# A change to a kernel

A Trainium2 kernel in raw Bass. Each change is traced through the code before it is run; then its result is given, and at the end why.

## The inputs

The reference program's inputs, by name, type and shape:

~~~text
x: float32 [128, 64, 768]
adj: bool [128, 64, 64]
L0_gnn_Wq: float32 [768, 768]
L0_gnn_bq: float32 [768]
L0_gnn_Wk: float32 [768, 768]
L0_gnn_bk: float32 [768]
L0_gnn_Wv: float32 [768, 768]
L0_gnn_bv: float32 [768]
L0_gnn_Wf: float32 [768, 768]
L0_gnn_bf: float32 [768]
L1_gnn_W: float32 [12, 768, 64]
L1_gnn_b: float32 [64]
L1_gnn_w_src: float32 [12, 64, 1]
L1_gnn_w_dst: float32 [12, 64, 1]
L1_gnn_H_w: float32 [768, 768]
L1_gnn_H_b: float32 [768]
~~~

## The kernel

This version passes the check below. Parts that the changes do not touch are left out, as marked.

~~~python
from contextlib import ExitStack
import concourse.bass as bass
import numpy as np
from concourse import mybir
F32 = mybir.dt.float32
F16 = mybir.dt.float16
BF16 = mybir.dt.bfloat16
U32 = mybir.dt.uint32
U8 = mybir.dt.uint8
ALU = mybir.AluOpType
ACT = mybir.ActivationFunctionType
AX_X = mybir.AxisListType.X
AX_XY = mybir.AxisListType.XY
MAX_OVER_PARTITIONS = bass.bass_isa.ReduceOp.max
P = 128
T = 2
# ... lines 17 to 20 left out
DMA = 16
HN = 1024.0
W_TOP = 2.0 ** 13
HV = 2.0 ** -19
# ... lines 25 to 27 left out
WQ, WK, WV, WF, WL, WG = range(6)
BY_LARGEST = (WV, WL)
def after(eng, sem, count):
    if not isinstance(count, int) or count > 0:
        eng.wait_ge(sem, count)
def after_alone(eng, passed, sem, count):
    if isinstance(count, int):
        return after(eng, sem, count)
    count = eng.snap(count)
    eng.wait_ge(passed, 1)
    eng.wait_ge(sem, count)
def build_two_layer_gnn(nc, x, adj, wq, bq, wk, bk, wv, bv, wf, bf, wl, b1, w_src, w_dst, wg, bg, out):
    G, N, C = x.shape
    KT = C // P
    H0, H1 = C // 128, w_src.shape[0]
    E1 = C // H1
    PARTS1 = 3 * H1
    GROUPS = G * N // (P * T)
# ... lines 46 to 50 left out
    with ExitStack() as ctx:
        def sb(name, shape, dt=F32):
            return ctx.enter_context(nc.sbuf_tensor(name, shape, dt))
        def sem(name):
            return ctx.enter_context(nc.semaphore(name))
        pair_att = [ctx.enter_context(nc.psum_tensor(f"pair_att{t}", [P, 1024], F32)) for t in range(2)]
        pair_prj = [ctx.enter_context(nc.psum_tensor(f"pair_prj{t}", [P, 1024], F32)) for t in range(2)]
# ... lines 58 to 61 left out
        bg_row = sb("bg_row", [P, C])
        src_row = sb("src_row", [P, C])
        dst_row = sb("dst_row", [P, C])
# ... lines 65 to 67 left out
        ident = sb("ident", [P, P])
# ... lines 69 to 80 left out
        minus_half = sb("minus_half", [P, T])
# ... lines 82 to 86 left out
        w_undo = sb("w_undo", [P, 8])
# ... lines 88 to 91 left out
        bn_out = [sb(f"bn_out{n}", [P, T, 2, 6]) for n in range(2)]
# ... lines 93 to 96 left out
        keep_rstd = sb("keep_rstd", [P, T])
        keep_shift = sb("keep_shift", [P, T])
# ... lines 99 to 101 left out
        src_dst = sb("src_dst", [P, T, 2, H1])
# ... lines 103 to 106 left out
        def units(first, n):
            return arena[:, first * C:(first + n) * C]
# ... lines 109 to 113 left out
        h1v_hi, h1v_lo = split(0, "p (t c) -> p t c", t=T)
        gate = tiles(2)
        s1, s2, s3 = units(4, 1), units(5, 1), units(6, 1)
        pt1_hi, pt1_lo = split(7, "p (a n) -> p a n", a=H1)
        ht1_hi, ht1_lo = split(9, "p (k n) -> p k n", k=KT)
        keep = tiles(11)
        rows = tiles(13)
        x1 = tiles(15)
# ... lines 122 to 125 left out
        pt0 = units(21, 2).rearrange("p (t h n) -> p t h n", t=T, h=H0)
        p0_place = sb("p0_place", [P, (T * H0 + 2) * N])
        p0 = p0_place[:, N:N + C].rearrange("p (h n) -> p h n", h=T * H0)
        p1_place = sb("p1_place", [P, (T * (H1 + 1) + 1) * N])
# ... lines 130 to 139 stand in the diff
        const_loaded = sem("const_loaded")
        columns_loaded = sem("columns_loaded")
# ... lines 142 to 144 left out
        eye_made = sem("eye_made")
# ... lines 146 to 152 left out
        rows_loaded = sem("rows_loaded")
# ... lines 154 to 158 left out
        bn_done = [sem(f"bn_done{n}") for n in range(2)]
# ... lines 160 to 193 left out
        x1_ready = sem("x1_ready")
        kept = sem("kept")
        h_psum = sem("h_psum")
        h_hi_ready = sem("h_hi_ready")
        th_ready = sem("th_ready")
        h_ready = sem("h_ready")
        src_prod = sem("src_prod")
        dst_prod = sem("dst_prod")
        src_ready = sem("src_ready")
        dst_ready = sem("dst_ready")
# ... lines 204 to 212 left out
        g_psum = sem("g_psum")
        g_ready = sem("g_ready")
        gate_ready = sem("gate_ready")
# ... lines 216 to 221 left out
        exp1_ready = sem("exp1_ready")
# ... lines 223 to 226 left out
        pt1_psum = sem("pt1_psum")
        pt1_hi_ready = sem("pt1_hi_ready")
        pt1_ready = sem("pt1_ready")
        o_psum = sem("o_psum")
        o_norm = sem("o_norm")
        o_biased = sem("o_biased")
        o_min = sem("o_min")
        h_again = sem("h_again")
        o_exp = sem("o_exp")
# ... lines 236 to 238 left out
        summed = sem("summed")
        y_ready = sem("y_ready")
        block = ctx.enter_context(nc.Block())
        def columns(half):
            return slice(half * (C // 2), (half + 1) * (C // 2))
        def diagonal(pair, g):
            v = pair.rearrange("p (w n) -> p w n", n=P)
            return v[N * g:N * g + N, 1 - g:7 - g, N * g:N * g + N]
# ... lines 247 to 302 left out
        def _(pe):
            def weight(m, k, part):
                return (w_hi, w_lo)[part][:, m, k, :]
            def project_rows(m, lhs, t, pair, done):
                for lo, hi in ((0, 512), (512, C)):
                    for k in range(KT):
                        for n, (a, b) in enumerate(((0, 0), (0, 1), (1, 0))):
                            mm = nc.tensor.matmul(pair[:, lo:hi], lhs(a, k), weight(m, k, b)[:, lo:hi],
                                                  start=(k == 0 and n == 0), stop=(k == KT - 1 and n == 2))
                mm.then_inc(done, 1)
            def project_columns(m, half, pair, done):
                for c in range(3):
                    o = (3 * half + c) * P
                    for k in range(KT):
                        for n, (a, b) in enumerate(((0, 0), (0, 1), (1, 0))):
                            mm = nc.tensor.matmul(pair[:, c * 256:(c + 1) * 256], weight(m, k, a)[:, o:o + P],
                                                  (ht0_hi, ht0_lo)[b][:, k, :],
                                                  start=(k == 0 and n == 0), stop=(k == KT - 1 and n == 2))
                mm.then_inc(done, 1)
            def transpose_rows(t, done):
# ... lines 323 to 335 stand in the diff
                    parts = ((pt1_hi, h1v_hi), (pt1_hi, h1v_lo), (pt1_lo, h1v_hi))
                    for n, (pt, hv) in enumerate(parts):
                        mm = nc.tensor.matmul(pair_att[t][:, c], pt[:, a, :], hv[:, t, c], start=(n == 0), stop=(n == 2))
                mm.then_inc(o_psum, 1)
            pe.wait_ge(eye_made, 2)
            for t in range(T):
                pe.wait_ge(rows0_ready, t + 1)
                transpose_rows(t, t0_psum)
            def one(i, now, mid, last, nxt):
# ... lines 345 to 351 stand in the diff
                        pe.wait_ge(v_ready, 2 * i + t + 1)
                    project_rows(WL, lambda a, k: (ht1_hi, ht1_lo)[a][:, k, t * P:(t + 1) * P], t,
                                 pair_prj[t], h_psum)
                if now:
                    if first:
                        pe.wait_ge(weight_ready, 2 * WQ + 1)
# ... lines 358 to 360 left out
                if last:
                    pe.wait_ge(exp1_ready, 2 * p + 1)
# ... lines 363 to 365 left out
                if now:
                    if first:
                        pe.wait_ge(weight_ready, 2 * WQ + 2)
# ... lines 369 to 374 left out
                if last:
                    pe.wait_ge(h_ready, 2 * p + 2)
                    pe.wait_ge(pt1_ready, 4 * p + 2)
                    attend1(0)
                if now:
                    if first:
# ... lines 381 to 387 stand in the diff
                    transpose_p1(1, 1)
                if now:
                    if first:
# ... lines 391 to 404 left out
                if now:
                    pe.wait_ge(k_ready, 2 * i + 2)
                    for t in range(T):
# ... lines 408 to 413 left out
                        for h in range(H0):
                            mm = nc.tensor.matmul(pair_att[t][:, h * P:(h + 1) * P], qt[:, h, t * P:(t + 1) * P],
# ... lines 416 to 436 left out
                for t in range(T):
# ... lines 438 to 444 left out
                    if now:
                        pe.wait_ge(v_ready, 2 * i + t + 1)
                        pe.wait_ge(pt0_ready, 2 * i + t + 1)
                        for h in range(H0):
                            mm = nc.tensor.matmul(pair_att[t][:, h * P:(h + 1) * P], vals[:, t, h * P:(h + 1) * P],
# ... lines 450 to 464 left out
                if mid:
# ... lines 466 to 477 left out
                    for t in range(T):
                        pe.wait_ge(logit_lhs_ready, 2 * j + t + 1)
                        pe.wait_ge(logit_rhs_ready, 2 * j + t + 1)
                        for lo, hi in ((0, 512), (512, C)):
                            mm = nc.tensor.matmul(pair_att[t][:, lo:hi], logit_lhs[0:3 * PARTS1, t, :],
# ... lines 483 to 496 left out
        def _(dve):
            made = [0]
            def scale(ins):
# ... lines 500 to 502 left out
            def col(tensor, n):
                return tensor[:, n:n + 1]
# ... lines 505 to 507 left out
            def largest(m, half):
                dve.wait_ge(weight_loaded[m][half], DMA)
                nc.vector.tensor_reduce(w_top[:, m, half:half + 1], staging[m][:, :, columns(half)], AX_XY, ALU.max,
                                        apply_absolute_value=True).then_inc(weight_top[m], 1)
            def scale_weight(m):
                dve.wait_ge(weight_all, m + 1)
                scale(nc.vector.tensor_tensor(col(w_pow, m), w_all[:, m, 0:1], w_all[:, m, 1:2],
                                              ALU.max if m in BY_LARGEST else ALU.add))
                power_of_two(col(w_pow, m), col(w_pow, m))
                scale(nc.vector.reciprocal(col(w_rec, m), col(w_pow, m)))
                nc.vector.tensor_scalar(col(w_scale, m), col(w_rec, m), W_TOP, None, ALU.mult).then_inc(weight_scaled, 1)
                undo = 1.0 / W_TOP if m == WF else 1.0 / (W_TOP * HN)
                scale(nc.vector.tensor_scalar(col(w_undo, m), col(w_pow, m), undo, None, ALU.mult))
                if m == WV:
                    dve.wait_ge(const_loaded, 6 * DMA)
                    scale(nc.vector.tensor_reduce(col(w_pow, 6), bv_row[:], AX_X, ALU.max, apply_absolute_value=True))
                    power_of_two(col(w_pow, 6), col(w_pow, 6))
                    scale(nc.vector.tensor_scalar(col(v_bound, 0), col(w_pow, 6), 2.0, None, ALU.mult))
                    scale(nc.vector.scalar_tensor_tensor(col(v_bound, 0), col(w_pow, WV), 2048.0, col(v_bound, 0),
                                                         ALU.mult, ALU.add))
                    power_of_two(col(v_bound, 1), col(v_bound, 0))
                    scale(nc.vector.reciprocal(col(v_bound, 2), col(v_bound, 1)))
                    scale(nc.vector.tensor_scalar(col(v_bound, 2), col(v_bound, 2), V_TOP, None, ALU.mult))
                    scale(nc.vector.tensor_scalar(bv_row[:], bv_row[:], col(v_bound, 2), None, ALU.mult))
                    scale(nc.vector.tensor_tensor(col(w_undo, WV), col(w_undo, WV), col(v_bound, 2), ALU.mult))
                if m == WF:
                    scale(nc.vector.tensor_scalar(col(v_bound, 3), col(v_bound, 1), 1.0 / V_TOP, None, ALU.mult))
                    scale(nc.vector.tensor_tensor(col(w_undo, WF), col(w_undo, WF), col(v_bound, 3), ALU.mult))
                if m == WL:
                    scale(nc.vector.tensor_scalar(col(w_undo, 7), col(w_undo, WL), 1.0 / HV, None, ALU.mult))
            def low_weight(m, half):
                dve.wait_ge(weight_hi, 2 * m + half + 1)
# ... lines 540 to 551 stand in the diff
                dve.wait_ge(mean_done[n], g + 1)
                nc.vector.tensor_scalar(var_eps[n][:], mean_var[n][:, :, 1], EPS, 1.0 / (HN * HN), ALU.add, ALU.mult)\
                    .then_inc(var_ready[n], 1)
                dve.wait_ge(rstd_ready[n], g + 1)
                nc.vector.scalar_tensor_tensor(shift[n][:], mean_var[n][:, :, 0], -1.0, rstd[n][:],
                                               ALU.mult, ALU.mult).then_inc(shift_ready[n], 1)
            def low_part_transposed(t, g, hi_t, lo_t, hi_ready, ready):
                dve.wait_ge(hi_ready, 2 * g + t + 1)
                nc.vector.tensor_tensor(lo_t[:, :, t * P:(t + 1) * P],
                                        pair_prj[t][:, 0:C].rearrange("p (k n) -> p k n", k=KT),
                                        hi_t[:, :, t * P:(t + 1) * P], ALU.subtract).then_inc(ready, 1)
            def biased_columns(half, pair, dst, bias, m, ready):
                nc.vector.scalar_tensor_tensor(
# ... lines 565 to 577 stand in the diff
                dve.wait_ge(exp1_ready, n)
                nc.vector.tensor_reduce(sum1[:, t, :], p1[:, t], AX_X, ALU.add).then_inc(sum1_ready, 1)
                dve.wait_ge(sum1_ready, n)
                nc.vector.reciprocal(rinv1[:, t, :], sum1[:, t, :]).then_inc(rinv1_ready, 1)
                dve.wait_ge(rinv1_ready, n)
                nc.vector.tensor_scalar(rinv1[:, t, :], rinv1[:, t, :], col(w_undo, 7), None, ALU.mult)\
                    .then_inc(rinv1_scaled, 1)
            def heads1(ap):
                return ap.rearrange("p (a n) -> p a n", a=H1)
            def output_first(t, p):
                s1, s2, s3 = scratch(t, p)
                dve.wait_ge(rinv1_scaled, 2 * p + t + 1)
                dve.wait_ge(o_psum, 2 * p + t + 1)
                nc.vector.tensor_tensor(heads1(s1), heads1(pair_att[t][:, 0:C]),
                                        rinv1[:, t, :].unsqueeze(2).broadcast_to([P, H1, E1]), ALU.mult)\
                    .then_inc(o_norm, 1)
            def output_min(t, p):
                s1, s2, s3 = scratch(t, p)
                dve.wait_ge(o_biased, 2 * p + t + 1)
                nc.vector.tensor_scalar(s2, s1, 0.0, None, ALU.min).then_inc(o_min, 1)
            def output_last(t, p):
                s1, s2, s3 = scratch(t, p)
                n = 2 * p + t + 1
                dve.wait_ge(o_exp, n)
                nc.vector.scalar_tensor_tensor(s1, s2, -1.0, s1, ALU.add, ALU.max).then_inc(elu_ready, 1)
                dve.wait_ge(elu_ready, n)
                dve.wait_ge(h_again, n)
                nc.vector.tensor_tensor(s2, s1, s3, ALU.subtract).then_inc(diff_ready, 1)
                dve.wait_ge(diff_ready, n)
                dve.wait_ge(gate_ready, n)
                nc.vector.scalar_tensor_tensor(s2, gate[:, t, :], 1.0, s2, ALU.add, ALU.mult).then_inc(gated, 1)
                dve.wait_ge(gated, n)
                nc.vector.scalar_tensor_tensor(keep[:, t, :], s2, 0.5, keep[:, t, :], ALU.mult, ALU.add)\
                    .then_inc(summed, 1)
            dve.wait_ge(eye_made, 1)
            nc.vector.tensor_copy(ident_bf[:], ident[:]).then_inc(rows_marked, 1)
            nc.vector.tensor_reduce(of_head[:], ident[:, 0:3 * PARTS1].rearrange("p (q a) -> p a q", a=H1), AX_X,
                                    ALU.add).then_inc(rows_marked, 1)
            nc.vector.tensor_reduce(of_graph[:], ident[:, PARTS1:3 * PARTS1].rearrange("p (g q) -> p g q", g=2), AX_X,
                                    ALU.add).then_inc(rows_marked, 1)
# ... lines 618 to 621 left out
            nc.vector.tensor_copy(logit_lhs[:].rearrange("p t (g n) -> p t g n", g=2),
                                  of_graph[:].unsqueeze(1).unsqueeze(3).broadcast_to([P, T, 2, N]))\
                .then_inc(rows_marked, 1)
# ... lines 625 to 634 stand in the diff
            largest(WV, 1)
            low_weight(WK, 0)
            dve.wait_ge(columns_loaded, 2 * DMA)
            def one(i, now, mid, last, nxt):
# ... lines 639 to 645 stand in the diff
                    dve.wait_ge(q_psum, 2 * i + 1)
                    biased_columns(0, pair_prj[0], qt, bq_col, WQ, q_ready)
                if isinstance(i, int) and i == 1:
# ... lines 649 to 656 left out
                if now:
                    dve.wait_ge(q_psum, 2 * i + 2)
                    biased_columns(1, pair_prj[1], qt, bq_col, WQ, q_ready)
                if first:
                    low_weight(WV, 0)
                if tail:
                    low_part_transposed(0, j, ht1_hi, ht1_lo, ht1_hi_ready, ht1_ready)
# ... lines 664 to 691 stand in the diff
                if last:
# ... lines 693 to 698 stand in the diff
                    dve.wait_ge(adj_loaded, DMA * (i + 1))
                    nc.vector.tensor_scalar(bias0[:], adj_u8[:], -1.0, NEG_L0, ALU.add, ALU.mult).then_inc(bias0_made, 1)
# ... lines 701 to 712 left out
                    nc.vector.tensor_reduce(max0[:], p0, AX_X, ALU.max).then_inc(max0_ready, 1)
                    dve.wait_ge(max0_ready, i + 1)
# ... lines 715 to 720 stand in the diff
                                                   ALU.mult, ALU.add).then_inc(v_ready, 1)
                    dve.wait_ge(exp0_ready, i + 1)
                    nc.vector.tensor_reduce(sum0[:], p0, AX_X, ALU.add).then_inc(sum0_ready, 1)
                    dve.wait_ge(sum0_ready, i + 1)
                    nc.vector.reciprocal(rinv0[:], sum0[:]).then_inc(rinv0_ready, 1)
                    dve.wait_ge(rinv0_ready, i + 1)
                    nc.vector.tensor_tensor(p0, p0, rinv0[:].unsqueeze(2).broadcast_to(wide), ALU.mult)\
# ... lines 728 to 753 stand in the diff
                        low_part_transposed(t, i + 1, ht0_hi, ht0_lo, ht0_hi_ready, ht0_ready)
                if now:
# ... lines 756 to 760 left out
                if first:
                    largest(WL, 0)
                    largest(WL, 1)
                def keep_x1(t):
                    dve.wait_ge(bf_added, 2 * i + t + 1)
# ... lines 766 to 771 stand in the diff
                    part = parts[:].rearrange("p t s (k a) -> p (t s) k a", k=3)
                    dve.wait_ge(src_ready, 2 * j + 2)
                    dve.wait_ge(dst_ready, 2 * j + 2)
                    nc.vector.tensor_copy(part[:, :, 0, :], whole).then_inc(part1_ready, 1)
                    dve.wait_ge(part1_ready, j + 1)
                    nc.vector.tensor_tensor(left, whole, part[:, :, 0, :], ALU.subtract).then_inc(rest_ready, 1)
# ... lines 778 to 782 left out
                def spread_over_heads(t):
                    dve.wait_ge(rhs_psum, 2 * j + t + 1)
                    rows_of = slice(0, 3 * PARTS1)
                    nc.vector.tensor_tensor(
                        logit_rhs[t].rearrange("p (a n) -> p a n", a=H1),
                        pair_att[t][rows_of, 512:512 + N].unsqueeze(1).broadcast_to([3 * PARTS1, H1, N]),
                        of_head[rows_of, :].unsqueeze(2).broadcast_to([3 * PARTS1, H1, N]), ALU.mult)\
                        .then_inc(logit_rhs_ready, 1)
                def mask_and_shift(t):
# ... lines 792 to 796 left out
                    nc.vector.copy_predicated(p1[:, t], not_adj[:, t, :].unsqueeze(1).broadcast_to([P, H1, N]),
                                              neg_l1[:].unsqueeze(2).broadcast_to([P, H1, N])).then_inc(masked1, 1)
                    dve.wait_ge(masked1, n)
                    nc.vector.tensor_reduce(max1[:, t, :], p1[:, t], AX_X, ALU.max).then_inc(max1_ready, 1)
                    dve.wait_ge(max1_ready, n)
                    nc.vector.tensor_tensor(p1[:, t], p1[:, t], max1[:, t, :].unsqueeze(2).broadcast_to([P, H1, N]),
                                            ALU.subtract).then_inc(shifted1, 1)
# ... lines 804 to 826 stand in the diff
                if now:
                    after(dve, masked1, 2 * j + 2)
                    nc.vector.tensor_scalar(not_adj[:], adj_u8[:], -1.0, 1.0, ALU.mult, ALU.add)\
# ... lines 830 to 836 left out
        def _(act):
            def magnitudes(m, half):
                act.wait_ge(weight_loaded[m][half], DMA)
                nc.scalar.activation(w_hi[:, m, :, columns(half)], staging[m][:, :, columns(half)], ACT.Abs,
                                     accum_out=w_top[:, m, half:half + 1]).then_inc(weight_top[m], 1)
            def high_weight(m, half):
                act.wait_ge(weight_scaled, m + 1)
                nc.scalar.activation(w_hi[:, m, :, columns(half)], staging[m][:, :, columns(half)], ACT.Copy,
                                     scale=w_scale[:, m:m + 1]).then_inc(weight_hi, 1)
            def normalise(n, src, ready):
                for t in range(T):
                    nc.scalar.activation(rows[:, t, :], src[:, t, :], ACT.Relu, bias=shift[n][:, t:t + 1],
                                         scale=rstd[n][:, t:t + 1]).then_inc(ready, 1)
            def high_part_transposed(t, g, psum, hi_t, hi_ready):
                act.wait_ge(psum, 2 * g + t + 1)
# ... lines 852 to 885 stand in the diff
                for half in range(2):
                    high_weight(m, half)
# ... lines 888 to 891 left out
            def one(i, now, mid, last, nxt):
                j, p = i - 1, i - 2
                first = isinstance(i, int) and i == 0
                tail, final = mid and not now, last and not mid
# ... lines 896 to 900 left out
                if mid:
                    act.wait_ge(shift_ready[1], j + 1)
                    act.wait_ge(t0_psum, 2 * i + 2 if now else 2 * GROUPS)
                    normalise(1, x1, rows1_ready)
                if last and not tail:
                    pt1_high(0, 0, p)
# ... lines 907 to 915 stand in the diff
                    for t in range(T):
                        high_part_transposed(t, j, t1_psum, ht1_hi, ht1_hi_ready)
                if tail:
# ... lines 919 to 925 stand in the diff
                    nc.scalar.activation(p0, p0, ACT.Exp).then_inc(exp0_ready, 1)
                if now:
# ... lines 928 to 930 left out
                if nxt:
                    act.wait_ge(shift_ready[0], i + 2)
                    normalise(0, rows, rows0_ready)
                def h_high(t):
                    act.wait_ge(h_psum, 2 * j + t + 1)
# ... lines 936 to 946 stand in the diff
                    for g in range(2):
                        r = slice(N * g, N * g + N)
                        pt = nc.scalar.activation(pt0[r, t, :, r], diagonal(pair_att[t][:], g), ACT.Copy)
                    pt.then_inc(pt0_ready, 1)
# ... lines 951 to 956 stand in the diff
                    probabilities_transposed(0)
                if mid:
# ... lines 959 to 964 left out
                if now:
                    for t in range(T):
                        act.wait_ge(ct_psum, 2 * i + t + 1)
                        nc.scalar.activation(ct_hi[:, t].rearrange("p k n -> p (k n)"), pair_att[t][:, 0:C], ACT.Copy)\
                            .then_inc(ct_hi_ready, 1)
                if first:
# ... lines 971 to 983 stand in the diff
                            .then_inc(logit_lhs_ready, 1)
                    for t in range(T):
# ... lines 986 to 993 stand in the diff
                if first:
                    for m in (WL, WG):
# ... lines 996 to 999 left out
        def _(pool):
            nc.gpsimd.memset(ident[:], 0.0).then_inc(eye_cleared, 1)
            pool.wait_ge(eye_cleared, 1)
            nc.gpsimd.affine_select(out=ident[:], in_=ident[:], compare_op=ALU.not_equal, fill=1.0, base=0,
                                    pattern=[[-1, P]], channel_multiplier=1).then_inc(eye_made, 1)
            nc.gpsimd.memset(in_graph[:], 0.0).then_inc(eye_cleared, 1)
            nc.gpsimd.memset(neg_l1[:], NEG_L1).then_inc(const_made, 1)
            nc.gpsimd.memset(minus_half[:], -0.5).then_inc(const_made, 1)
# ... lines 1008 to 1010 left out
            for g in range(2):
                pool.wait_ge(const_made, 4 + g)
                nc.gpsimd.memset(in_graph[N * g:N * g + N, g:g + 1], 1.0).then_inc(const_made, 1)
            pool.wait_ge(const_made, 6)
            nc.gpsimd.memset(p0_place[:], 0.0).then_inc(eye_cleared, 1)
            nc.gpsimd.memset(p1_place[:], 0.0).then_inc(eye_cleared, 1)
            pool.wait_ge(eye_made, 1)
            nc.gpsimd.tensor_tensor(node_eye[:], ident[:, 0:N], ident[:, N:P], ALU.add).then_inc(eye_made, 1)
# ... lines 1019 to 1023 left out
            def power(n, g):
                pool.wait_ge(var_ready[n], g + 1)
                nc.gpsimd.tensor_tensor(rstd[n][:], var_eps[n][:], minus_half[:], ALU.pow).then_inc(rstd_ready[n], 1)
            power(0, 0)
            for m in (WQ, WK, WV, WF):
                top_weight(m)
            pool.wait_ge(eye_made, 2)
            pool.wait_ge(const_loaded, 6 * DMA)
# ... lines 1032 to 1044 stand in the diff
                    nc.gpsimd.tensor_tensor(o, o, b1_row[:].unsqueeze(1).broadcast_to([P, H1, E1]), ALU.add)\
                        .then_inc(o_biased, 1)
                def add_h(t):
                    pool.wait_ge(summed, 2 * p + t + 1)
                    nc.gpsimd.tensor_tensor(keep[:, t, :], keep[:, t, :], scratch(t, p)[2], ALU.add)\
                        .then_inc(y_ready, 1)
                def keep_copy():
                    after(pool, out_stored, 2 * DMA * j)
                    after(pool, rows1_ready, 2 * j + 2)
                    both = to_true[:].broadcast_to([P, T])
# ... lines 1055 to 1064 stand in the diff
                        add_bias(t)
                        add_h(t)
                if mid and not tail:
# ... lines 1068 to 1084 stand in the diff
                        nc.gpsimd.tensor_tensor(x1[:, t, :], x1[:, t, :], bf_row[:], ALU.add).then_inc(bf_added, 1)
                if mid:
                    pool.wait_ge(parts_ready, j + 1)
                    shape = [P, T, 2, PARTS1]
                    nc.gpsimd.tensor_tensor(
                        dst_terms[:, :, PARTS1:].rearrange("p t (g q) -> p t g q", g=2),
                        parts[:, :, 1, :].unsqueeze(2).broadcast_to(shape),
                        in_graph[:].unsqueeze(1).unsqueeze(3).broadcast_to(shape), ALU.mult)\
# ... lines 1093 to 1098 stand in the diff
            steps(pool, one)
_INS = ['x', 'adj', 'L0_gnn_Wq', 'L0_gnn_bq', 'L0_gnn_Wk', 'L0_gnn_bk', 'L0_gnn_Wv', 'L0_gnn_bv', 'L0_gnn_Wf',
        'L0_gnn_bf', 'L1_gnn_W', 'L1_gnn_b', 'L1_gnn_w_src', 'L1_gnn_w_dst', 'L1_gnn_H_w', 'L1_gnn_H_b']
def kernel(**inputs):
# ... lines 1103 to 1107 left out
    heads, features, width = arrays['L1_gnn_W'].shape
# ... lines 1109 to 1117 left out
~~~

## The check

Each version is built for the chip and then run in the instruction-level simulator with its race detector on. The run must end, and the outputs must be finite and agree with the reference within bounds. A version can fail by a data race, a semaphore race, a deadlock, NaN or inf, wrong values, a read of memory that it has not written, or a refusal by the build. The simulator fills memory that was never written with NaN and refuses most reads of bytes that still belong to an earlier tile.

## Change 1, to the kernel above

~~~diff
--- before.py
+++ after.py
@@ -130,10 +130,14 @@
         p1 = p1_place[:, N:].rearrange("p (t a n) -> p t a n", t=T, a=H1 + 1)[:, :, 0:H1, :]
         vals = p1_place[:, 0:T * C].rearrange("p (t c) -> p t c", t=T)
         late_hi, late_lo = [w[:, WL:WG + 1].rearrange("p m k n -> p (m k n)").bitcast(F32) for w in (w_hi, w_lo)]
-        def is_last_tile(t, g):
-            return isinstance(g, int) and g == GROUPS - 1 and t == T - 1
+        def is_late(t, g):
+            return isinstance(g, int) and g >= GROUPS - 2 and t == T - 1
         def scratch(t, g):
-            return (units(13, 1), units(14, 1), units(15, 1)) if is_last_tile(t, g) else (s1, s2, s3)
+            return (units(17, 1), units(18, 1), units(19, 1)) if is_late(t, g) else (s1, s2, s3)
+        def tanh_scratch(t, g):
+            if isinstance(g, int) and g == GROUPS - 1:
+                return ((units(20, 1), units(13, 1), units(14, 1)), (units(21, 1), units(22, 1), s3))[t]
+            return s1, s2, s3
         logit_rhs = [s.bitcast(BF16)[0:3 * PARTS1, 0:C] for s in (s2, s3)]
         staging = [s.rearrange("p (k n) -> p k n", k=KT)
                    for s in (units(0, 6), units(6, 6), late_hi, late_lo, units(0, 6), units(6, 6))]
@@ -323,13 +327,13 @@
                 for k in range(KT):
                     mm = nc.tensor.transpose(pair_prj[t][:, k * P:(k + 1) * P], rows[:, t, k * P:(k + 1) * P], ident[:])
                 mm.then_inc(done, 1)
-            def transpose_windows(pair, place, block, done):
+            def transpose_windows(pair, place, block, done, psum=pair_att):
                 for w in range(7):
                     c = (block + w) * N
-                    mm = nc.tensor.transpose(pair_att[pair][:, w * P:(w + 1) * P], place[:, c:c + 2 * N], ident[:])
+                    mm = nc.tensor.transpose(psum[pair][:, w * P:(w + 1) * P], place[:, c:c + 2 * N], ident[:])
                 mm.then_inc(done, 1)
-            def transpose_p1(t, half):
-                transpose_windows(half, p1_place, t * (H1 + 1) + 6 * half, pt1_psum)
+            def transpose_p1(t, half, psum=pair_att):
+                transpose_windows(half, p1_place, t * (H1 + 1) + 6 * half, pt1_psum, psum)
             def attend1(t):
                 for a in range(H1):
                     c = slice(a * E1, (a + 1) * E1)
@@ -345,7 +349,7 @@
                 j, p = i - 1, i - 2
                 first = isinstance(i, int) and i == 0
                 first_mid = isinstance(i, int) and i == 1
-                tail = mid and not now
+                tail, final = mid and not now, last and not mid
                 def project_h(t):
                     pe.wait_ge(ht1_ready, 2 * j + t + 1)
                     if now:
@@ -381,7 +385,11 @@
                         pe.wait_ge(weight_ready, 2 * WK + 1)
                     pe.wait_ge(q_ready, 2 * i + 1)
                     project_columns(WK, 0, pair_prj[0], k_psum)
-                if last:
+                if final:
+                    pe.wait_ge(exp1_ready, 2 * p + 2)
+                    transpose_p1(1, 0, pair_prj)
+                    transpose_p1(1, 1, pair_prj)
+                elif last:
                     pe.wait_ge(exp1_ready, 2 * p + 2)
                     pe.wait_ge(o_norm, 2 * p + 1)
                     transpose_p1(1, 0)
@@ -540,12 +548,15 @@
                 nc.vector.scalar_tensor_tensor(w_lo[:, m, :, columns(half)], staging[m][:, :, columns(half)],
                                                col(w_scale, m), w_hi[:, m, :, columns(half)],
                                                ALU.mult, ALU.subtract).then_inc(weight_ready, 1)
-            def statistics(n, src, g):
+            def moments(n, src, t):
+                for c in range(2):
+                    nc.vector.bn_stats(bn_out[n][:, t, c, :], src[:, t, c * (C // 2):(c + 1) * (C // 2)])\
+                        .then_inc(bn_done[n], 1)
+            def statistics(n, src, g, begun=False):
                 for t in range(T):
-                    for c in range(2):
-                        bn = nc.vector.bn_stats(bn_out[n][:, t, c, :], src[:, t, c * (C // 2):(c + 1) * (C // 2)])
-                bn.then_inc(bn_done[n], 1)
-                after_alone(dve, eye_made, bn_done[n], g + 1)
+                    if not begun:
+                        moments(n, src, t)
+                after_alone(dve, eye_made, bn_done[n], 2 * T * (g + 1))
                 for t in range(T):
                     ag = nc.vector.bn_aggr(mean_var[n][:, t, :], bn_out[n][:, t].rearrange("p c s -> p (c s)"))
                 ag.then_inc(mean_done[n], 1)
@@ -565,13 +576,13 @@
                     dst[:, 3 * half:3 * half + 3, :], pair[:, 0:C].rearrange("p (c n) -> p c n", c=3), col(w_undo, m),
                     bias[:, 3 * half:3 * half + 3].unsqueeze(2).broadcast_to([P, 3, 2 * P]),
                     ALU.mult, ALU.add).then_inc(ready, 1)
-            def pt1_low(t, half, p):
+            def pt1_low(t, half, p, psum=pair_att):
                 dve.wait_ge(pt1_hi_ready, 4 * p + 2 * t + half + 1)
                 heads = slice(6 * half, 6 * half + 6)
                 for g in range(2):
                     r = slice(N * g, N * g + N)
                     lo = nc.vector.tensor_tensor(
-                        pt1_lo[r, heads, r], diagonal(pair_att[half][:], g), pt1_hi[r, heads, r], ALU.subtract)
+                        pt1_lo[r, heads, r], diagonal(psum[half][:], g), pt1_hi[r, heads, r], ALU.subtract)
                 lo.then_inc(pt1_ready, 1)
             def sum_and_invert(t, g):
                 n = 2 * g + t + 1
@@ -625,10 +636,11 @@
             dve.wait_ge(eye_cleared, 4)
             dve.wait_ge(rows_loaded, DMA)
             statistics(0, rows, 0)
+            largest(WQ, 1)
             scale_weight(WQ)
-            low_weight(WQ, 0)
             for t in range(T):
                 low_part_transposed(t, 0, ht0_hi, ht0_lo, ht0_hi_ready, ht0_ready)
+            low_weight(WQ, 0)
             low_weight(WQ, 1)
             largest(WV, 0)
             scale_weight(WK)
@@ -639,7 +651,16 @@
                 j, p = i - 1, i - 2
                 first = isinstance(i, int) and i == 0
                 tail, final = mid and not now, last and not mid
-                if mid:
+                def h_low(t):
+                    dve.wait_ge(th_ready, 2 * j + t + 1)
+                    nc.vector.scalar_tensor_tensor(h1v_lo[:, t, :], pair_prj[t][:, 0:C], HV, h1v_hi[:, t, :],
+                                                   ALU.mult, ALU.subtract).then_inc(h_ready, 1)
+                def source_and_target(t):
+                    dve.wait_ge(src_prod, 2 * j + t + 1)
+                    nc.vector.tensor_reduce(src_dst[:, t, 0, :], heads1(tanh_scratch(t, j)[1]), AX_X, ALU.add).then_inc(src_ready, 1)
+                    dve.wait_ge(dst_prod, 2 * j + t + 1)
+                    nc.vector.tensor_reduce(src_dst[:, t, 1, :], heads1(tanh_scratch(t, j)[2]), AX_X, ALU.add).then_inc(dst_ready, 1)
+                if mid and not tail:
                     dve.wait_ge(x1_ready, 2 * j + 2)
                     statistics(1, x1, j)
                 if now:
@@ -664,28 +685,34 @@
                     low_part_transposed(1, j, ht1_hi, ht1_lo, ht1_hi_ready, ht1_ready)
                 if last:
                     output_first(0, p)
+                if final:
+                    pt1_low(1, 0, p, pair_prj)
+                    pt1_low(1, 1, p, pair_prj)
+                if last:
                     output_min(0, p)
-                if final:
-                    sum_and_invert(1, p)
                 if now:
                     dve.wait_ge(k_psum, 2 * i + 1)
                     biased_columns(0, pair_prj[0], kt, bk_col, WK, k_ready)
                 if first:
                     low_weight(WV, 1)
-                    scale_weight(WF)
+                if tail:
+                    pt1_low(1, 0, p)
+                    pt1_low(1, 1, p)
+                if final:
+                    output_first(1, p)
                 if last:
-                    if tail or final:
-                        pt1_low(1, 0, p)
-                        pt1_low(1, 1, p)
-                        output_last(0, p)
-                    else:
-                        output_last(0, p)
-                        pt1_low(1, 0, p)
-                        pt1_low(1, 1, p)
+                    output_last(0, p)
+                if last and now:
+                    pt1_low(1, 0, p)
+                    pt1_low(1, 1, p)
                 if now:
                     dve.wait_ge(k_psum, 2 * i + 2)
                     biased_columns(1, pair_prj[1], kt, bk_col, WK, k_ready)
-                if last:
+                if first:
+                    scale_weight(WF)
+                if tail:
+                    h_low(0)
+                if last and not final:
                     output_first(1, p)
                 if mid and not tail:
                     low_part_transposed(0, j, ht1_hi, ht1_lo, ht1_hi_ready, ht1_ready)
@@ -693,6 +720,8 @@
                     output_min(1, p)
                 if mid and not tail:
                     low_part_transposed(1, j, ht1_hi, ht1_lo, ht1_hi_ready, ht1_ready)
+                if tail:
+                    source_and_target(0)
                 if last:
                     output_last(1, p)
                 if now:
@@ -715,6 +744,8 @@
                     nc.vector.tensor_tensor(p0, p0, max0[:].unsqueeze(2).broadcast_to(wide), ALU.subtract)\
                         .then_inc(shifted0, 1)
                     if first:
+                        dve.wait_ge(rows_loaded, DMA * (i + 2))
+                        statistics(0, rows, i + 1)
                         low_weight(WF, 0)
                     dve.wait_ge(v_psum, 2 * i + 1)
                     nc.vector.scalar_tensor_tensor(vals[:, 0, :], pair_prj[0][:, 0:C], col(w_undo, WV), bv_row[:],
@@ -728,26 +759,16 @@
                         .then_inc(p0_ready, 1)
                     if first:
                         low_weight(WF, 1)
-                        dve.wait_ge(rows_loaded, DMA * (i + 2))
-                        statistics(0, rows, i + 1)
                     dve.wait_ge(v_psum, 2 * i + 2)
                     nc.vector.scalar_tensor_tensor(vals[:, 1, :], pair_prj[1][:, 0:C], col(w_undo, WV), bv_row[:],
                                                    ALU.mult, ALU.add).then_inc(v_ready, 1)
                 if nxt and not first:
                     dve.wait_ge(rows_loaded, DMA * (i + 2))
                     statistics(0, rows, i + 1)
-                def h_low(t):
-                    dve.wait_ge(th_ready, 2 * j + t + 1)
-                    nc.vector.scalar_tensor_tensor(h1v_lo[:, t, :], pair_prj[t][:, 0:C], HV, h1v_hi[:, t, :],
-                                                   ALU.mult, ALU.subtract).then_inc(h_ready, 1)
-                def source_and_target(t):
-                    dve.wait_ge(src_prod, 2 * j + t + 1)
-                    nc.vector.tensor_reduce(src_dst[:, t, 0, :], heads1(s2), AX_X, ALU.add).then_inc(src_ready, 1)
-                    dve.wait_ge(dst_prod, 2 * j + t + 1)
-                    nc.vector.tensor_reduce(src_dst[:, t, 1, :], heads1(s3), AX_X, ALU.add).then_inc(dst_ready, 1)
-                if mid:
+                if mid and not tail:
                     h_low(0)
                     source_and_target(0)
+                if mid:
                     h_low(1)
                 if nxt:
                     for t in range(T):
@@ -766,6 +787,10 @@
                     dve.wait_ge(f_psum, 2 * i + t + 1)
                     nc.vector.scalar_tensor_tensor(x1[:, t, :], pair_prj[t][:, 0:C], col(w_undo, WF), x1[:, t, :],
                                                    ALU.mult, ALU.add).then_inc(x1_ready, 1)
+                def gate_argument(t):
+                    dve.wait_ge(g_psum, 2 * j + t + 1)
+                    nc.vector.scalar_tensor_tensor(gate[:, t, :], pair_prj[t][:, 0:C], col(w_undo, WG), bg_row[:],
+                                                   ALU.mult, ALU.add).then_inc(g_ready, 1)
                 def split_source_and_target():
                     whole = src_dst[:].rearrange("p t s a -> p (t s) a")
                     left = rest[:].rearrange("p t s a -> p (t s) a")
@@ -804,23 +829,30 @@
                 if mid:
                     source_and_target(1)
                     split_source_and_target()
-                    for t in range(T):
-                        dve.wait_ge(g_psum, 2 * j + t + 1)
-                        nc.vector.scalar_tensor_tensor(gate[:, t, :], pair_prj[t][:, 0:C], col(w_undo, WG), bg_row[:],
-                                                       ALU.mult, ALU.add).then_inc(g_ready, 1)
-                        if t == (1 if tail else 0):
-                            spread_over_heads(0)
-                            spread_over_heads(1)
+                    gate_argument(0)
+                    spread_over_heads(0)
+                    spread_over_heads(1)
+                    gate_argument(1)
                     after_alone(dve, eye_made, not_adj_made, j + 1)
                     mask_and_shift(0)
+                before_tail = now and not nxt
                 if now:
                     keep_x1(0)
+                if before_tail:
+                    dve.wait_ge(x1_ready, 2 * i + 1)
+                    moments(1, x1, 0)
                 if first:
                     scale_weight(WL)
                 if mid:
                     mask_and_shift(1)
+                if before_tail:
+                    keep_x1(1)
+                    dve.wait_ge(x1_ready, 2 * i + 2)
+                    moments(1, x1, 1)
+                    statistics(1, x1, i, begun=True)
+                if mid:
                     sum_and_invert(0, j)
-                if now:
+                if now and not before_tail:
                     keep_x1(1)
                 if mid and not tail:
                     sum_and_invert(1, j)
@@ -852,34 +884,36 @@
                 nc.scalar.activation(hi_t[:, :, t * P:(t + 1) * P],
                                      pair_prj[t][:, 0:C].rearrange("p (k n) -> p k n", k=KT), ACT.Copy)\
                     .then_inc(hi_ready, 1)
-            def pt1_high(t, half, p):
+            def pt1_high(t, half, p, psum=pair_att):
                 act.wait_ge(pt1_psum, 4 * p + 2 * t + half + 1)
                 for g in range(2):
                     r = slice(N * g, N * g + N)
                     hi = nc.scalar.activation(
-                        pt1_hi[r, 6 * half:6 * half + 6, r], diagonal(pair_att[half][:], g), ACT.Copy)
+                        pt1_hi[r, 6 * half:6 * half + 6, r], diagonal(psum[half][:], g), ACT.Copy)
                 hi.then_inc(pt1_hi_ready, 1)
             def exponentials1(t, g):
                 act.wait_ge(shifted1, 2 * g + t + 1)
                 nc.scalar.activation(p1[:, t], p1[:, t], ACT.Exp).then_inc(exp1_ready, 1)
+            def h_from_kept(t, p):
+                after(act, y_ready, 2 * p if is_late(t, p) else 2 * p + t)
+                act.wait_ge(kept, p + 1)
+                nc.scalar.activation(scratch(t, p)[2], keep[:, t, :], ACT.Relu, bias=keep_shift[:, t:t + 1],
+                                     scale=keep_rstd[:, t:t + 1]).then_inc(h_again, 1)
+            def output_exp(t, p):
+                act.wait_ge(o_min, 2 * p + t + 1)
+                nc.scalar.activation(scratch(t, p)[1], scratch(t, p)[1], ACT.Exp).then_inc(o_exp, 1)
             def output_parts(t, p):
-                s1, s2, s3 = scratch(t, p)
-                if not is_last_tile(t, p):
-                    after(act, y_ready, 2 * p + t)
-                act.wait_ge(kept, p + 1)
-                nc.scalar.activation(s3, keep[:, t, :], ACT.Relu, bias=keep_shift[:, t:t + 1],
-                                     scale=keep_rstd[:, t:t + 1]).then_inc(h_again, 1)
-                act.wait_ge(o_min, 2 * p + t + 1)
-                nc.scalar.activation(s2, s2, ACT.Exp).then_inc(o_exp, 1)
+                h_from_kept(t, p)
+                output_exp(t, p)
             act.wait_ge(const_made, 6)
+            nc.scalar.activation(keep_shift[:], minus_half[:], ACT.Abs)
             magnitudes(WQ, 0)
             act.wait_ge(shift_ready[0], 1)
             normalise(0, rows, rows0_ready)
-            magnitudes(WQ, 1)
-            high_weight(WQ, 0)
             for t in range(T):
                 high_part_transposed(t, 0, t0_psum, ht0_hi, ht0_hi_ready)
-            high_weight(WQ, 1)
+            for half in range(2):
+                high_weight(WQ, half)
             for half in range(2):
                 magnitudes(WK, half)
             for m in (WK, WV):
@@ -907,9 +941,17 @@
                     pt1_high(0, 1, p)
                     if final:
                         exponentials1(1, p)
-                    output_parts(0, p)
-                    pt1_high(1, 0, p)
-                    pt1_high(1, 1, p)
+                        h_from_kept(0, p)
+                        h_from_kept(1, p)
+                        act.wait_ge(o_psum, 2 * p + 1)
+                        pt1_high(1, 0, p, pair_prj)
+                        pt1_high(1, 1, p, pair_prj)
+                        output_exp(0, p)
+                        output_exp(1, p)
+                    else:
+                        output_parts(0, p)
+                        pt1_high(1, 0, p)
+                        pt1_high(1, 1, p)
                 if mid:
                     if isinstance(i, int) and i == 1:
                         act.wait_ge(weight_ready, 12)
@@ -919,7 +961,8 @@
                     output_parts(0, p)
                     pt1_high(1, 0, p)
                     pt1_high(1, 1, p)
-                if last:
+                    h_from_kept(1, p)
+                elif last and not final:
                     output_parts(1, p)
                 if now:
                     act.wait_ge(shifted0, i + 1)
@@ -936,11 +979,13 @@
                     nc.scalar.activation(h1v_hi[:, t, :], pair_prj[t][:, 0:C], ACT.Copy, scale=HV)\
                         .then_inc(h_hi_ready, 1)
                 def h_tanh(t):
-                    if t == 0:
+                    if tail:
+                        pass
+                    elif t == 0:
                         after(act, diff_ready, 2 * p + 2)
                     else:
                         act.wait_ge(dst_prod, 2 * j + 1)
-                    nc.scalar.activation(s1, pair_prj[t][:, 0:C], ACT.Tanh, scale=w_undo[:, WL:WL + 1])\
+                    nc.scalar.activation(tanh_scratch(t, j)[0], pair_prj[t][:, 0:C], ACT.Tanh, scale=w_undo[:, WL:WL + 1])\
                         .then_inc(th_ready, 1)
                 def probabilities_transposed(t):
                     act.wait_ge(pt0_psum, 2 * i + t + 1)
@@ -951,6 +996,8 @@
                 if mid:
                     h_high(0)
                     h_tanh(0)
+                    if tail:
+                        output_exp(1, p)
                     h_high(1)
                 if now:
                     act.wait_ge(pt0_cleared, i + 1)
@@ -971,13 +1018,7 @@
                     act.wait_ge(weight_ready, 2 * (WV + 1))
                     for half in range(2):
                         magnitudes(WG, half)
-                def gates():
-                    for t in range(T):
-                        act.wait_ge(g_ready, 2 * j + t + 1)
-                        nc.scalar.activation(gate[:, t, :], gate[:, t, :], ACT.Tanh, scale=0.5).then_inc(gate_ready, 1)
                 if mid:
-                    if tail:
-                        gates()
                     for t in range(T):
                         act.wait_ge(lhs_psum, 2 * j + t + 1)
                         nc.scalar.activation(logit_lhs[0:PARTS1, t, :], pair_att[t][0:PARTS1, 0:P], ACT.Copy)\
@@ -986,8 +1027,9 @@
                         act.wait_ge(z_psum, 2 * j + t + 1)
                         nc.scalar.activation(p1[:, t], pair_att[t][:, 0:C].rearrange("p (a n) -> p a n", a=H1), ACT.Copy)\
                             .then_inc(z_ready, 1)
-                    if not tail:
-                        gates()
+                    for t in range(T):
+                        act.wait_ge(g_ready, 2 * j + t + 1)
+                        nc.scalar.activation(gate[:, t, :], gate[:, t, :], ACT.Tanh, scale=0.5).then_inc(gate_ready, 1)
                     exponentials1(0, j)
                     if not tail:
                         exponentials1(1, j)
@@ -1032,13 +1074,13 @@
             def one(i, now, mid, last, nxt):
                 j, p = i - 1, i - 2
                 first = isinstance(i, int) and i == 0
+                tail, final = mid and not now, last and not mid
                 if isinstance(i, int) and i == 1:
                     power(1, j)
                     pool.wait_ge(weight_ready, 12)
                     nc.gpsimd.memset(units(7, 2), 0.0).then_inc(pt1_cleared, 1)
-                elif mid:
+                elif mid and not tail:
                     power(1, j)
-                tail, final = mid and not now, last and not mid
                 def add_bias(t):
                     pool.wait_ge(o_norm, 2 * p + t + 1)
                     o = scratch(t, p)[0].rearrange("p (a n) -> p a n", a=H1)
@@ -1055,10 +1097,28 @@
                     nc.gpsimd.tensor_tensor(keep_rstd[:], rstd[1][:], both, ALU.mult)
                     nc.gpsimd.tensor_tensor(keep_shift[:], shift[1][:], both, ALU.mult)
                     nc.gpsimd.tensor_copy(keep, x1).then_inc(kept, 1)
+                def products(t):
+                    th, by_src, by_dst = tanh_scratch(t, j)
+                    pool.wait_ge(th_ready, 2 * j + t + 1)
+                    if tail:
+                        pool.wait_ge(y_ready, 2 * p + 1)
+                    elif t == 0:
+                        after(pool, summed, 2 * p + 2)
+                    else:
+                        pool.wait_ge(dst_ready, 2 * j + 1)
+                    nc.gpsimd.tensor_tensor(by_src, th, src_row[:], ALU.mult).then_inc(src_prod, 1)
+                    nc.gpsimd.tensor_tensor(by_dst, th, dst_row[:], ALU.mult).then_inc(dst_prod, 1)
                 if final:
                     add_bias(0)
                     add_bias(1)
                     add_h(0)
+                    add_h(1)
+                elif tail:
+                    add_bias(0)
+                    add_h(0)
+                    add_bias(1)
+                    products(0)
+                    products(1)
                     add_h(1)
                 elif last:
                     for t in range(T):
@@ -1068,17 +1128,9 @@
                     keep_copy()
                 if nxt:
                     power(0, i + 1)
-                if mid:
-                    for t in range(T):
-                        pool.wait_ge(th_ready, 2 * j + t + 1)
-                        if t == 0:
-                            after(pool, summed, 2 * p + 2)
-                            if tail:
-                                pool.wait_ge(y_ready, 2 * p + 2)
-                        else:
-                            pool.wait_ge(dst_ready, 2 * j + 1)
-                        nc.gpsimd.tensor_tensor(s2, s1, src_row[:], ALU.mult).then_inc(src_prod, 1)
-                        nc.gpsimd.tensor_tensor(s3, s1, dst_row[:], ALU.mult).then_inc(dst_prod, 1)
+                if mid and not tail:
+                    products(0)
+                    products(1)
                 if now:
                     pool.wait_ge(x1_loaded, DMA * (i + 1))
                     for t in range(T):
@@ -1093,6 +1145,8 @@
                         .then_inc(dst_terms_ready, 1)
                     if tail:
                         keep_copy()
+                if now and not nxt:
+                    power(1, i)
                 if first:
                     top_weight(WL)
                     top_weight(WG)
~~~

### Trace

**Step 1. The diff, in order.**
- Arena: `is_late` sends tile 1 of the last two groups to units 17, 18, 19. `tanh_scratch` gives the last group units 20, 13, 14 and 21, 22, s3.
- PE: `transpose_windows` and `transpose_p1` take a `psum` argument. The final step transposes into `pair_prj` without the `o_norm` wait.
- DVE `moments`/`statistics`: `bn_done` now rises 4 per group instead of 1.
- DVE `pt1_low`: `psum` argument.
- DVE start: `largest(WQ, 1)` added, `low_weight(WQ, 0)` moved.
- DVE step: `h_low` and `source_and_target` defined earlier. No statistics in the tail.
- DVE output part: reordered for tail and final. The block `if final: sum_and_invert(1, p)` is deleted.
- DVE: `statistics(0, rows, i + 1)` of step 0 moved up.
- DVE: `gate_argument` split out. The tail's moments are taken one step earlier.
- ACT: `output_parts` split in two, `magnitudes(WQ, 1)` dropped, an early write of `keep_shift` added, final reordered, gates always after `z_ready`.
- Pool: `products` split out, tail reordered, `power(1, i)` moved to the step before the tail.

**Step 2. Constants.** The slices `N * g:N * g + N` for two g, and `diagonal` with windows of 2N = P, give N = 64. Let L = GROUPS - 1. The tail step is i = L + 1 with j = L, p = L - 1. The final step is i = L + 2 with p = L.

**Step 3. Do the `bn_done` counts agree?** `moments` increments twice per t, so a group gives 2·2 = 4, and the wait is `2 * T * (g + 1)`: 4 for g = 0, 8 for g = 1. With `begun=True` the two earlier `moments` calls supply the same four. `bn_out[n]` is rewritten by the same engine only after the earlier `mean_done` wait. The count is consistent.

**Step 4. Can the early tail statistics block?** At i = L, DVE runs `moments(1, x1, 0)` after `x1_ready` 2L+1, then `statistics(..., begun=True)`, which waits `rstd_ready[1]` L+1. Pool raises that in `power(1, i)` after `bf_added` and after `parts_ready` j+1. DVE sends the parts in `split_source_and_target()`, earlier in its queue, so there is no cycle. `keep_copy` of group L-1 reads `rstd[1]` and `shift[1]`, and stands before that `power` in the Pool stream, over the same partitions. The overwrite comes later, behind Pool's wait on `dst_ready` in `products(1)`, which DVE raises only after a `dst_prod` that Pool issues behind `keep_copy`.

**Step 5. Start of the kernel.** `weight_top[WQ]` still gets two increments, one from ACT `magnitudes(WQ, 0)` and one from DVE `largest(WQ, 1)`. The two halves are combined by `ALU.add`: a sum of magnitudes plus a maximum still bounds every element, so the scale stays safe. DVE `statistics(0, rows, 0)` needs Pool's `power(0, 0)`, which stands before `top_weight`. `largest` precedes `scale_weight(WQ)`. No cycle is found. The body of `top_weight` is left out.

**Step 6. Tail buffers.** Is unit 13 or 14 (`rows`) still being read when `products(0)` writes? Pool waits `th_ready` 2L+1, which follows `h_psum`, which follows the PE transposes of tile 0. The order of tile 1's transposes is in left-out lines. s3 is reused for t = 1 after `pool.wait_ge(y_ready, 2 * p + 1)`, and `add_h(0)` is its last reader. Units 17 to 20 belong to left-out names; their owners cannot be checked here.

**Step 7. Does the tail wait in a circle?** DVE: `output_first(0)`, `output_min(0)`, `pt1_low(1, ·)`, `output_last(0)`, `h_low(0)`, `output_first(1)`, `output_min(1)`, `source_and_target(0)`, `output_last(1)`. ACT: `output_parts(0)`, `pt1_high(1, ·)`, `h_from_kept(1)`, `h_high(0)`, `h_tanh(0)`, `output_exp(1)`. Pool: `add_bias(0)`, `add_h(0)`, `add_bias(1)`, `products(0)`, `products(1)`, `add_h(1)`. `output_first(1)` raises `o_norm` for `add_bias(1)`, whose `o_biased` feeds `output_min(1)`. Then `products(0)` feeds `source_and_target(0)`. `output_exp(1)` needs `o_min` 2p+2, which DVE raises before `output_last(1)`. These printed orders fit together.

**Step 8. Final step, PSUM.** PE writes `pair_prj` after only `exp1_ready` 2L+2. Could DVE still be reading gate sums there? That increment comes from `exponentials1(1, p)` on ACT, and ACT has already waited `g_ready` for both tiles in the tail, each raised by the DVE read itself. The bank is free. `pt1_hi` is overwritten after `act.wait_ge(o_psum, 2 * p + 1)`, so the PE reads of half t = 0 are over.

**Step 9. Final step, the removed block.** `output_first(1, p)` begins with

`dve.wait_ge(rinv1_scaled, 2 * p + t + 1)`

With p = L and t = 1 the value is 2L + 2 = 2·GROUPS. Only `sum_and_invert` increments that semaphore, once per call. Which calls remain?
- `sum_and_invert(0, j)` under `if mid`: once for each j = 0..L, giving GROUPS.
- `sum_and_invert(1, j)` under `if mid and not tail`: j = 0..L-1, giving GROUPS - 1.
- `if final: sum_and_invert(1, p)`: deleted. No `+` line of the diff calls it again.

The sum is 2·GROUPS - 1. With GROUPS = 4, say, the printed calls give 7 and the wait asks for 8.

**Step 10. Could an unseen line supply the missing one?** The left-out lines are the same before and after. The earlier version reached 2·GROUPS with exactly the deleted call, so another would be a duplicate. The hunk's counts (28 lines before, 34 after) match the printed lines, so no line is missing within it. For tile 1 of group L, `exponentials1(1, p)` runs in the final step, so its sum can only be formed there; DVE's printed final sequence holds `output_first(0)`, `pt1_low` twice, `output_min(0)`, `output_first(1)`, and no sum.

**Step 11. What follows from it.** DVE stops in `output_first(1, L)`. `o_norm` stays at 2L+1, so Pool stops in `add_bias(1)` at `o_norm` 2L+2, ahead of `add_h(0)`. ACT stops in `output_exp`: `o_min` 2L+2 never comes. PE owes nothing more that could free them. No other engine touches `rinv1_scaled`.

**Step 12. Weighing.** The missing inversion is met on every schedule, at the end of the last group. The tail reuse of units 13, 14 and 17 to 22 is the riskiest memory change, but the printed waits order it as far as they show. The forecast is a hang: the vector queue waits for ever on `rinv1_scaled` at 2·GROUPS while only 2·GROUPS - 1 increments exist.

Verdict before the run: it deadlocks (chance of passing: 4 in 100).

### Result

The version deadlocked.

~~~text
DeadlockException: Deadlock detected!
simulate(): machine quiescent with 9 timeline(s) still parked — deadlock:
  The program has branches, so an instruction said to be still to come may never run.
  Core 0: DVE is stuck at I-3978 (EventSemaphore, just before kernel.py:602): rinv1_scaled (Sem206) is 63 and must be >= 64. Everything found on this core that adds to it has run; DVE I-3959 (TensorScalarPtr, kernel.py:594) is the last in program order.
  Core 0: PE is stuck at I-4593 (EventSemaphore, just after kernel.py:342): barrier_Pool_Activation_PE_DVE_SP_release (Sem97) is 0 and must be >= 1. PL I-4600 (EventSemaphore) would add 4, but comes 6 instructions after I-4580, where PL is stuck.
  Core 0: ACT is stuck at I-4396 (Activation, kernel.py:904): o_min (Sem214) is 63 and must be >= 64. DVE I-3991 (TensorScalarPtr, kernel.py:608) would add 1, but comes 8 instructions after I-3978, where DVE is stuck.
  Core 0: PL is stuck at I-4580 (TensorTensor, kernel.py:1087): o_norm (Sem212) is 63 and must be >= 64. DVE I-3979 (TensorTensor, kernel.py:602) would add 1, but comes 1 instruction after I-3978, where DVE is stuck.
  Core 0: SP is stuck at I-165 (DMACopy, kernel.py:291): y_ready (Sem221) is 62 and must be >= 63. PL I-4582 (TensorTensor, kernel.py:1091) would add 1, but comes 1 instruction after I-4580, w
~~~

## Trying a fix

Step 9 found this fault. DVE's `rinv1_scaled` at 63, wanted 64, is its 2·GROUPS - 1 against 2·GROUPS, so GROUPS is 32. ACT's `o_min`, PL's `o_norm` and SP's `y_ready` lag behind it. The deleted call belongs before the final step's `output_first(1, p)`.

~~~diff
--- before.py
+++ after.py
@@ -700,4 +700,5 @@
                     pt1_low(1, 1, p)
                 if final:
+                    sum_and_invert(1, p)
                     output_first(1, p)
                 if last:
~~~

The restored call brings `rinv1_scaled` to 64. Its wait on `exp1_ready` cannot close a circle: ACT raises that count before the final `pt1_high(1, 0, p, pair_prj)`, which DVE's preceding `pt1_low` already needs. `p1` tile 1 is only read from then on, by PE and DVE. The remaining risk is a fault that the hang hid: the final step's reuse of units 17 to 19 and the last stores had not fully run. Chance of passing: 85 in 100.

The patched version passed the check.

The pass confirms the cause, and the added line cures the fault: `rinv1` of the last tile is computed again before it is read. It does not show what a chip does, as the patched version was not run on one. Nothing of the change is given up, apart from the deletion of that call. Written directly after `output_min(0, p)`, under `if final:` as before the change, the call would come at the same place in DVE's order, since no block between the two places runs in the final step.

## Why change 1 failed

A wait for a count can pass only if the code supplies that many increments; `rinv1_scaled` gains one for each `sum_and_invert` call. Before the change, the final step's call stood ahead of `output_first(1, p)` and gave the last. A chip would hang too (not run): the Trainium skill's page "Debugging Trainium Hangs" names unsatisfiable semaphore waits as a usual cause.

The trace in hindsight. The forecast was right, and by the real cause. Steps 9 and 10 decided it and hold: the first by counting the remaining calls, the second by excluding a hidden replacement. The stops that step 11 gives for DVE, Pool and ACT agree with the message.

Step 6 (the order of tile 1's transposes, the owners of units 17 to 20) and step 5 (the body of `top_weight`) were left open on left-out lines. The patched version keeps those accesses, so its pass settles them for the simulator only.

To carry over. When a change deletes or moves a call that increments a semaphore, count for each wait on it, last tile included, the increments that can come before that wait has passed, and compare the sum with the count waited for.
